# A change to a kernel

A Trainium2 kernel in raw Bass. Each change is traced through the code before it is run; then its result is given, and at the end why.

## The inputs

From the reference program:

~~~python
kernel_name = 'mk_pixart_resid_d2_seqx_r4_0a0f34'
~~~

The reference program's inputs, by name, type and shape:

~~~text
x: float32 [8, 256, 256]
ctx_1024: float32 [8, 120, 256]
condB_tau: float32 [8]
fside_BxS2_0: float32 [8, 120]
L0_xcond_Wq: float32 [256, 256]
L0_xcond_bq: float32 [256]
L0_xcond_Wk: float32 [256, 256]
L0_xcond_bk: float32 [256]
L0_xcond_Wv: float32 [256, 256]
L0_xcond_bv: float32 [256]
L0_xcond_Wo: float32 [256, 256]
L0_xcond_bo: float32 [256]
L0_ffn_ln1_g: float32 [256]
L0_ffn_ln1_b: float32 [256]
L0_ffn_ln2_g: float32 [256]
L0_ffn_ln2_b: float32 [256]
L0_ffn_wq: float32 [256, 256]
L0_ffn_bq: float32 [256]
L0_ffn_wk: float32 [256, 256]
L0_ffn_bk: float32 [256]
L0_ffn_wv: float32 [256, 256]
L0_ffn_bv: float32 [256]
L0_ffn_wo: float32 [256, 256]
L0_ffn_bo: float32 [256]
L0_ffn_gate_w: float32 [256, 8]
L0_ffn_gate_b: float32 [8]
L0_ffn_w1: float32 [8, 256, 1024]
L0_ffn_b1: float32 [8, 1024]
L0_ffn_w2: float32 [8, 1024, 256]
L0_ffn_b2: float32 [8, 256]
L1_xcond_Wq: float32 [256, 256]
L1_xcond_bq: float32 [256]
L1_xcond_Wk: float32 [256, 256]
L1_xcond_bk: float32 [256]
L1_xcond_Wv: float32 [256, 256]
L1_xcond_bv: float32 [256]
L1_xcond_Wo: float32 [256, 256]
L1_xcond_bo: float32 [256]
L1_ffn_Wc: float32 [256, 32, 4]
L1_ffn_bc: float32 [32, 4]
L1_ffn_W1: float32 [32, 4, 256, 32]
L1_ffn_b1: float32 [32, 4, 32]
L1_ffn_W2: float32 [32, 4, 256, 32]
L1_ffn_b2: float32 [32, 4, 256]
~~~

## The kernel

This version passes the check below. Parts that the changes do not touch are left out, as marked.

~~~python
from contextlib import ExitStack
import concourse.bass as bass
from concourse import mybir
from concourse.alu_op_type import AluOpType as ALU
F32 = mybir.dt.float32
BF = mybir.dt.bfloat16
I32 = mybir.dt.int32
U32 = mybir.dt.uint32
ACT = mybir.ActivationFunctionType
AX = mybir.AxisListType
NT = 16
NB = 8
CK = 120
CK2 = 2 * CK
CAP = 2048
NTILE = 23
EPS = 1e-5
QP = (0, 0, 0, 1, 1, 2)
KP = (0, 1, 2, 0, 1, 0)
T_KEYS = ((-3.01, -2.92, -2.8), (), (-3.03, -2.92, -2.8))
T_VALUES = -1.2
T_CROSS = (-3.7, -3.4, -2.95, -2.75, -2.5, -2.25)
T_SELF = (-3.95, -3.63, -3.61, -3.13, -2.78, -2.58, -2.33, -2.15)
EARLY = ((0, 0.213, 0.9), (0, 0.213, 0.9), (0, 0.35, 0.95))
T_MAX = ((-1.75, -0.312), (-1.57, -0.55), (-1.75, -0.312))
T_PROJECT = ((1.44, 1.57, 1.82, 2.56), (1.28, 1.36, 1.49, 1.66), (1.4, 1.5, 1.65, 2.03))
# ... lines 27 to 33 stand in the diff
T_WEIGHTS = (13.3, 13.5, 14.1, 14.3, 15.1, 15.3, 16.05)
V_BQ, V_BK = (0, 4, 8), (2, 6, 10)
V_G1, V_B1, V_G2, V_B2 = 12, 14, 16, 18
V_TAU, V_BC, V_BM1, V_BF1, V_GB = 20, 28, 29, 61, 125
C_DESC, C_K128, C_J, C_TIE, C_TRI, C_BASE, C_E, C_P, C_TOK = 0, 8, 24, 47, 79, 143, 151, 159, 160
def layer(n):
    return n // NB
def cross(n):
    return layer(n) != 1
def units(n):
    return 4 if cross(n) else 8
def place(n, u):
    hg = u if cross(n) else u // 2
    js = range(4) if cross(n) else (2 * (u % 2), 2 * (u % 2) + 1)
    return [(hg // 2, hg % 2, j) for j in js]
def pipeline(first, count, others):
# ... lines 50 to 52 left out
    def task(times, *segments):
        tasks.append([times, list(segments), 0])
    for n in range(first, first + count):
# ... lines 56 to 59 left out
        if cross(n):
# ... lines 61 to 63 left out
            task(at(T_CROSS), [("na", n, 0)], [("nb", n, 0)], [("zt", n)], [("qp", n)], [("qs", n)], [("qd", n), ("of", n)])
        else:
            task(at(T_SELF), [("na", n, 0)], [("nb", n, 1)], [("nb", n, 0)], [("zt", n)], [("qp", n)],
# ... lines 67 to 69 left out
        for qt in range(2):
            for u in range(per):
                segments.append(([("mh", n, 0)] if qt and u == 0 else []) + [("mx", n, qt * per + u)])
        segments += [[("mh", n, 1)], [("mt", n)]]
        task(at(even(2 * per + 3, *T_MAX[L])), *segments)
        task(at(T_PROJECT[L]), [("p0", n)], [("ps", n)], [("p1", n)], [("p2", n)])
        if L == 1:
            task(at(T_AFTER), [("xy", n), ("na", n, 2)], [("nb", n, 2), ("hs", n)], [("gt", n)], [("gl", n)], [("gr", n)],
                 [("gs", n)])
        if L == 2:
            task(at(T_FRONT), [("na", n, 3)], [("nb", n, 3)], [("ft", n)], [("fw", n)], [("fm", n)], [("fp", n)])
    for times, segments in others:
        task(times, *segments)
    tasks.sort(key=lambda t: t[0][0])
    out = []
    def sides(now):
        for t in tasks:
            times, segments, done = t
            while done < len(segments) and now >= times[min(done, len(times) - 1)]:
                out.extend(segments[done])
                done += 1
            t[2] = done
    for k in range(-60, 0):
        sides(k / 10)
    for n in range(first, first + count):
        m, U = n - first, units(n)
        for h in range(2 * U):
            if h % 2 == 0:
                out.append(("sc", n, h // 2))
            elif cross(n) and h > 1 or h % 4 == 1 and h > 1:
                out.append(("pv", n, h // 2 - 1))
            elif h == 1 and m and not cross(n - 1):
                out.append(("pv", n - 1, units(n - 1) - 1))
            sides(m + (h + 1) / (2 * U))
        if cross(n) or n + 1 == first + count:
            out.append(("pv", n, U - 1))
    for k in range(48):
        sides(count + k / 8)
    for t in tasks:
# ... lines 109 to 114 stand in the diff
        (T_LOADS, [[("ld", i)] for i in range(6)]),
        ((NB + 2.5,), [[("w3",)]]),
        (T_WEIGHTS, [[("ew", k)] for k in range(7)])])
    out += [("cnt",), ("fe", 0), ("fe", 1), ("fe", 2), ("ro", 0), ("fi", 0), ("ro", 1), ("own",)]
    for j in range(NTILE):
        out.append(("be", j))
        if j + 2 < NTILE:
            out.append(("ro", j + 2))
        if j + 1 < NTILE:
            out.append(("fi", j + 1))
        out.append(("se", j))
        if j in EARLY_KEYS:
            n = EARLY_KEYS[j]
            out += [("kp", n), ("ks", n), ("kr", n), ("kd", n)]
    out += [("a2",), ("tb", 2)]
    others = [([(0, 0.2, 0.9, b)[min(b, 3)] + t for t in (T_BEFORE[0], T_SUM.get(b, T_BEFORE[1]))], [[("bg", b)], [("ba", b)]])
# ... lines 131 to 141 stand in the diff
    for t in range(NT):
        if t + 1 < NT:
            out += [("tu", 2 * t + 2), ("tu", 2 * t + 3)]
        out.append(("cm", t))
    return out
STEPS = order()
def ordinals():
    no = {}
    for what, *key in STEPS:
        of = no.setdefault(what, {})
        of[tuple(key)] = len(of) + 1
    return no
# ... lines 154 to 159 stand in the diff
        users = list(users)
        for k, (step, left) in enumerate(users):
            self.of[step] = k % size
            self.free[step] = users[k - size][1] if k >= size else None
def bank_users():
    for what, *key in STEPS:
        s = (what, *key)
        if what in ("zt", "mx", "mt", "p1", "p2", "gt", "vp"):
            yield s, ({"zt": "z_turned", "mx": "max_done", "mt": "max_turned", "p1": "o_scaled", "p2": "resid",
                       "gt": "g_turned", "vp": "v_done"}[what], NO[what][tuple(key)])
        elif what in ("qp", "kp"):
            yield s, ("split_f", SPLIT[s] + 1)
        elif what == "gl":
            yield s, ("gate", 7 * (key[0] - 8) + 1)
        elif what == "gr":
            yield s, ("rank", 5 * (key[0] - 8) + 2)
        elif what == "ft":
            yield s, ("f_turned", 2 * (key[0] - 16) + 1)
        elif what == "fw":
            yield s, ("perm0", key[0] - 15)
        elif what == "fp":
            yield s, ("perm_turned", key[0] - 15)
        elif what == "cnt":
            yield s, ("rows_of", 1)
        elif what == "ro":
            yield s, ("zt_done", NO["ro"][tuple(key)])
        elif what == "e1":
            yield s, ("up", key[0] + 1)
        elif what == "e2":
            yield s, ("down", 8 * key[0] + key[1] + 1)
        elif what == "tu":
            yield s, ("turned_b" if key[0] % 2 else "turned_a", key[0] // 2 + 1)
SPLIT = {s: k for k, s in enumerate(s for s in STEPS if s[0] in ("qp", "kp"))}
UNIT = {s[1:]: k for k, s in enumerate(s for s in STEPS if s[0] == "sc")}
BANKS = Ring(3, bank_users())
def score_users():
    for what, *key in STEPS:
        s = (what, *key)
        if what == "sc":
            yield s, (("exp", UNIT[tuple(key)] + 1),)
# ... lines 200 to 206 stand in the diff
NORM = {s[1:]: k for k, s in enumerate(s for s in STEPS if s[0] == "na")}
NORMS = list(NORM)
HT = Ring(2, [(s, ("logits", s[1] - 7) if s[0] == "gt" else ("choice", s[1] - 15)) for s in STEPS if s[0] in ("gt", "ft")])
class Gate:
    def __init__(self, engine, sems):
        self.engine, self.sems, self.passed = engine, sems, {}
    def wait_ge(self, name, value):
        if self.passed.get(name, 0) < value:
            self.engine.wait_ge(self.sems[name], value)
            self.passed[name] = value
    def free(self, signal):
        if signal is not None:
            self.wait_ge(*signal)
# ... lines 220 to 222 left out
def key_slot(n):
    if cross(n):
        return n % NB // 2 % (4 if n < 16 else 3)
    return n % 4
def key_uses():
    sent, rows, before, last = {}, {}, {}, {}
    ns, nr = [0] * 4, [0] * 4
    for what, *key in STEPS:
        if what == "kd":
            n, k = key[0], key_slot(key[0])
# ... lines 233 to 235 left out
            before[n] = last.get((n < 16, k))
            last[n < 16, k] = n + 1 if cross(n) else n
    return sent, rows, before
KEY_SENT, KEY_ROWS, KEY_BEFORE = key_uses()
LOW = {(s[0][0] + "p", s[1]): k for k, s in enumerate(s for s in STEPS if s[0] in ("qs", "ks"))}
NB_AT = {s[1:]: k + 1 for k, s in enumerate(s for s in STEPS if s[0] == "nb")}
def twofold(n, i):
    return i == 0 and not cross(n)
def stats_done(k):
    return sum(6 if twofold(*s) else 5 for s in NORMS[:k])
# ... lines 246 to 248 left out
Z_STEPS = [s[1] for s in STEPS if s[0] == "zt"]
def build(nc, D, out, stack):
# ... lines 251 to 266 left out
    class Area:
        def __init__(self, start, end=nc.sbuf_usable_end):
            self.p, self.end = start, end
        def new(self, name, shape, dt=F32):
            t = at(name, shape, dt, self.p)
            self.p += size(shape, dt)
            assert self.p <= self.end, (name, self.p, self.end)
# ... lines 274 to 276 left out
    def over(ap, n, d):
        return ap.unsqueeze(d).broadcast_to([*ap.shape[:d], n, *ap.shape[d:]])
# ... lines 279 to 308 left out
    ctx = Area(r_end - 8192, r_end).new("ctx", [128, 2, NB * CK])
    kept_at = r_at - 2048
    kept = Area(kept_at, r_at)
    dsx, tb = kept.new("dsx", [3, NB * CK], BF), kept.ring("tb", 2, [128, 2, 8])
    class Attention:
        def __init__(self, tag):
            s, m = Area(s_at, kept_at), Area(r_at, r_end)
            self.ctx, self.dsx, self.tb = ctx, dsx, tb["ab".index(tag)]
# ... lines 317 to 336 left out
            if tag == "b":
                last = Area(far.p - 16 * CK2 * 2 - 8192, far.p - 8192)
                self.tke, self.rke = last.ring("tke", 2, [128, 2, CK2])
                self.spe = last.new("spe", [128, 3, 2 * CK2], BF)
# ... lines 341 to 347 left out
            assert m.p <= (r_end - 8192 if tag == "a" else r_at + 73728)
# ... lines 349 to 389 left out
    G = Area(r_at).new("G", [128, 2, 128, 64])
# ... lines 391 to 394 left out
    pT = fz.new("pT", [128, NT, 128], BF)
# ... lines 396 to 398 left out
    c2 = ta.new("c2", [128, 2, 128])
    Tmp = ta.ring("etmp", 4, [128, 8, 64])
    R = Area(r_at).new("R", [128, 2, 64, 128])
    Yn = Area(s_at).ring("Yn", 4, [128, 2, 256])
    names = ("idb va delta tb na nb split_m v_done max_done mh recip o_scaled resid gate rank cnt rows_of own mid_b "
             "ysum back fz perm sorted_b up down turned_b added "
             "z_turned split_f max_turned exp u_copied g_turned zt_done mid_a f_turned perm0 perm_turned sorted_a "
             "relu turned_a mhalf ohb0 rs split_r split_l offset xy y0 fr fl bd0 "
             "z_t proj v_t mx mt sc pv p1 p2 gt logits gr table ztr up_mm down_mm ft choice pt gp e1 e2 turn comb "
# ... lines 408 to 411 left out
    names += ["d_o0", "d_o1", "d_l0", "d_l1"] + [f"d_{w}_{t}" for w in ("ones", "sel") for t in "ab"]
    names += ["d_ones_c", "d_delta", "d_ctx", "d_dsx"]
    sems = {name: stack.enter_context(nc.semaphore(f"s_{name}")) for name in names}
    def vcol(i):
        return vec[:, i:i + 1]
    def bank(*step):
        return MB[BANKS.of[step]]
    def pair(*step):
        return PS[PAIRS.of[step]]
# ... lines 421 to 448 left out
    def ended(n):
        return "pv", UNIT[n, units(n) - 1] + 1
# ... lines 451 to 453 left out
    def norm_io(n, i):
        b = n % NB
        xs = [x[:, t, :] for t in (2 * b, 2 * b + 1)]
        ys = [y[:, t, :] for t in (2 * b, 2 * b + 1)]
        if i == 0:
            ready = ((f"d_x{b}", 16), ("resid", NO["p2"].get((n - 8,), 0)), ("back", b + 1))[layer(n)]
        else:
            ready = ("resid", NO["p2"].get((n,), 0))
        if (i == 0 and cross(n)) or i == 1:
            z = att(n).z[z_of(n) % 2]
            dst = [z[:, k, :] for k in range(2)]
        elif i == 3:
            dst = [Yz[b % 2][:, k, :] for k in range(2)]
        else:
            dst = ys
        return (ys if i == 2 else xs), dst, ready
    def normed(n):
        return "nb", NB_AT[n, 0 if cross(n) else 1]
    def tensor(e):
        g = Gate(e, sems)
        def z_turn(n):
            z, b = att(n).z[z_of(n) % 2], bank("zt", n)
# ... lines 476 to 478 left out
            for tt in range(2):
                for k in range(2):
                    i = e.transpose(b[:, 256 * k + 128 * tt:256 * k + 128 * tt + 128], z[:, tt, 128 * k:128 * k + 128], idf[:, :])
            i.then_inc(sems["z_t"], 1)
        def project_in(what, n):
            A, W, b = att(n), LW[layer(n)], bank(what, n)
            w = W.q if what == "qp" else W.k
            if what == "kp" and cross(n):
                rhs, cols = A.ctx[:, :, CK * (n % NB):CK * (n % NB) + CK2], CK2
# ... lines 488 to 498 left out
        def values_in(n):
            A, W, b = att(n), LW[layer(n)], bank("vp", n)
            if cross(n):
                lhs, m = [A.ctx[:, :, CK * (n % NB):CK * (n % NB) + CK]], CK
# ... lines 503 to 512 left out
        def maxima(n, u):
            A, b = att(n), bank("mx", n, u)
# ... lines 515 to 528 left out
        def max_turn(n):
            A, b = att(n), bank("mt", n)
# ... lines 531 to 536 left out
        def scores(n, u):
            A, ps = att(n), pair("sc", n, u)
# ... lines 539 to 543 left out
            for m, (half, gg, j) in enumerate(place(n, u)):
                for kt in range(tiles):
                    c, h = 256 * (tiles * m + kt), 2 * (4 * gg + j) + half
                    i = e.matmul(ps[0:keys, c:c + 256], K[0:101, h, keys * kt:keys * kt + keys], Q[0:101, h, :],
                                 start=True, stop=True)
            i.then_inc(sems["sc"], 1)
        def values(n, u):
# ... lines 551 to 559 left out
            for kt in range(tiles):
                for k, (p, m, (half, gg, j)) in enumerate(heads):
# ... lines 562 to 564 left out
                    if kt == tiles - 1 and k >= 4 - tiles:
                        i.then_inc(sems["pv"], 1)
        def sums_out(n):
            A, b = att(n), bank("p1", n)
            g.wait_ge(f"d_sel_{tag(n)}", 16)
            g.wait_ge("recip", 5 * count("p0", n))
            g.free(BANKS.free["p1", n])
            for k in range(4):
                i = e.matmul(b[:, 128 * k:128 * k + 128], A.sel[:, k, :], A.Lp[n % 2][:, :], start=True, stop=True)
            i.then_inc(sems["p1"], 1)
        def project_out(n):
            o, W, b = att(n).O[n % 2], LW[layer(n)], bank("p2", n)
            g.wait_ge("o_scaled", count("p1", n))
            g.free(BANKS.free["p2", n])
            for tt in range(2):
                for half in range(2):
                    i = e.matmul(b[:, 256 * tt:256 * tt + 256], o[:, half, 128 * tt:128 * tt + 128], W.o[:, half, :],
                                 start=half == 0, stop=half == 1)
            i.then_inc(sems["p2"], 1)
        def gate_turn(n):
            b = bank("gt", n)
            g.wait_ge("nb", NB_AT[n, 2])
            g.free(BANKS.free["gt", n])
            for tt in range(2):
                for k in range(2):
                    i = e.transpose(b[:, 256 * k + 128 * tt:256 * k + 128 * tt + 128],
                                    y[:, 2 * (n % NB) + tt, 128 * k:128 * k + 128], idf[:, :])
            i.then_inc(sems["gt"], 1)
        def gate_logits(n):
            b, h = bank("gl", n), hT[HT.of["gt", n]]
# ... lines 595 to 597 left out
            for tt in range(2):
                for k in range(2):
                    i = e.matmul(b[:, 8 * tt:8 * tt + 8], h[:, k, 128 * tt:128 * tt + 128], gw[:, k, :], start=k == 0, stop=k == 1)
            i.then_inc(sems["logits"], 1)
        def gate_rank(n):
            b, o = bank("gr", n), ohb[n % 2]
# ... lines 604 to 608 left out
            for tt in range(2):
                i = e.matmul(b[:, 8 * tt + 8:24], lo[:, 1, :], over(o[:, tt, :], 2 - tt, 1), start=False, stop=tt == 1)
            i.then_inc(sems["gr"], 1)
        def table():
            b = bank("cnt")
# ... lines 614 to 616 left out
        def tile_in(j):
            b = bank("ro", j)
# ... lines 619 to 624 left out
        def tile_up(j):
            ps, zz, w = pair("fi", j), mzT[j % 2], w1[j % 3]
# ... lines 627 to 632 left out
            for h in range(2):
                for f in range(4 * h, 4 * h + 4):
                    for k in range(2):
                        i = e.matmul(ps[:, 128 * f:128 * f + 128], w[:, k, 128 * f:128 * f + 128], zz[:, k, :],
# ... lines 637 to 647 left out
        def front_turn(n):
            b, zz = bank("ft", n), Yz[n % 2]
            g.wait_ge("nb", NB_AT[n, 3])
            g.free(BANKS.free["ft", n])
            for tt in range(2):
                for k in range(2):
                    i = e.transpose(b[:, 256 * k + 128 * tt:256 * k + 128 * tt + 128], zz[:, tt, 128 * k:128 * k + 128], idf[:, :])
            i.then_inc(sems["ft"], 1)
        def front_choice(n):
            b, h = bank("fw", n), hT[HT.of["ft", n]]
            g.wait_ge("d_wc", 16)
            g.wait_ge("f_turned", 2 * (n - 16) + 1)
            g.free(BANKS.free["fw", n])
            for k in range(2):
                i = e.matmul(b[:, 0:256], wc[:, k, :], h[:, k, :], start=k == 0, stop=k == 1)
            i.then_inc(sems["choice"], 1)
        def perm_turn(n):
            b, p = bank("fp", n), n - 16
            g.wait_ge("perm", 3 * (p + 1))
            g.free(BANKS.free["fp", n])
            for tt in range(2):
                i = e.transpose(b[:, 128 * tt:128 * tt + 128], perm[:, 8 * p + 4 * tt:8 * p + 4 * tt + 4, :], idf[:, :])
            i.then_inc(sems["pt"], 1)
        def sort(b, k):
            ps, done = pair("gp", b, k), 4 * (count("gp", b, k) - 1)
            g.wait_ge("perm_turned", b + 1)
            g.wait_ge("f_turned", 2 * (b + 1))
            g.wait_ge("fz", b + 1)
# ... lines 676 to 697 stand in the diff
                    s = 4 * (8 * b + q) + j
                    for k in range(2):
                        i = e.matmul(m[32 * j:32 * j + 32, 64 * q:64 * q + 64], v1[:, k, s, :], G[:, k, s, :],
                                     start=k == 0, stop=k == 1)
            i.then_inc(sems["e1"], 1)
        def sets_down(b, q):
            m, bd = bank("e2", b, q), BD[b % 2]
            g.wait_ge(f"d_v2{(0, 1, 2, 0)[b]}", 32 if b in (0, 3) else 16)
            g.wait_ge("relu", b + 1)
            g.free(BANKS.free["e2", b, q])
            for k in range(2):
                i = e.matmul(m[:, 256 * k:256 * k + 256], v2[:, 8 * b + q, 128 * k:128 * k + 128], bd[:, q, :, :],
                             start=True, stop=True)
            i.then_inc(sems["e2"], 1)
        def turn(m):
            b = bank("tu", m)
            g.wait_ge("down", 32)
            g.free(BANKS.free["tu", m])
            for n in range(2):
                for k in range(2):
                    i = e.transpose(b[:, 256 * n + 128 * k:256 * n + 128 * k + 128], R[:, k, 2 * m + n, :], idf[:, :])
            i.then_inc(sems["turn"], 1)
        def combine(t):
            ps = pair("cm", t)
# ... lines 722 to 725 left out
            for j in range(4):
                m, n = 2 * t + j // 2, j % 2
                i = e.matmul(ps[32 * j:32 * j + 32, 0:256], perm[:, 2 * m + n, :], Yn[m % 4][:, n, :], start=True, stop=True)
            i.then_inc(sems["comb"], 1)
        does = {"zt": z_turn, "qp": lambda n: project_in("qp", n), "kp": lambda n: project_in("kp", n), "vp": values_in,
                "mx": maxima, "mt": max_turn, "sc": scores, "pv": values, "p1": sums_out, "p2": project_out,
                "gt": gate_turn, "gl": gate_logits, "gr": gate_rank, "cnt": table, "ro": tile_in, "fi": tile_up,
                "se": tile_down, "ft": front_turn, "fw": front_choice, "fp": perm_turn, "gp": sort,
                "e1": sets_up, "e2": sets_down, "tu": turn, "cm": combine}
        for what, *key in STEPS:
            if what in does:
                does[what](*key)
    def scalar(e):
        g = Gate(e, sems)
        def turned(b, dst, step, scale=None, bias=None):
            if scale is None:
                return e.activation(dst[:, :, :], b[:, :].rearrange("p (k n) -> p k n", k=2), ACT.Identity)
            g.wait_ge("d_vec", 16)
            for k in range(2):
                i = e.activation(dst[:, k, :], b[:, 256 * k:256 * k + 256], ACT.Identity, bias=vcol(bias + k),
                                 scale=vcol(scale + k))
            return i
        def z_turn(n):
# ... lines 749 to 757 left out
            turned(bank("zt", n), att(n).zT[k % 2], n, *norm).then_inc(sems["z_turned"], 1)
        def project_in(what, n):
            A, b, k, L = att(n), bank(what, n), SPLIT[what, n], layer(n)
# ... lines 761 to 772 left out
            for dst in (hi, f32):
                if dst is f32:
                    g.wait_ge("split_r", k - 1)
                    g.wait_ge("delta", 4)
                for half in range(2):
                    src = b[:, 256 * half:256 * half + cols]
                    if what == "qp" and cross(n):
                        i = e.activation(dst[:, half, :], src, ACT.Identity, bias=A.tb[:, half, n % NB:n % NB + 1],
                                         scale=vcol(V_TAU + n % NB))
                    else:
                        i = e.activation(dst[:, half, :], src, ACT.Identity,
                                         bias=vcol((V_BQ if what == "qp" else V_BK)[L] + half))
            i.then_inc(sems["split_f"], 1)
        def max_turn(n):
# ... lines 787 to 789 left out
            e.activation(att(n).mT[n % 2][:, :], bank("mt", n)[0:32, 0:256], ACT.Identity).then_inc(sems["max_turned"], 1)
        def scores(n, u):
            unit = UNIT[n, u]
            keys, p, ps = CK if cross(n) else 128, att(n).P[unit % 3], pair("sc", n, u)
            g.wait_ge("sc", unit + 1)
            g.wait_ge("pv", unit - 2)
            e.activation(p[0:keys, :], ps[0:keys, :], ACT.Exp, scale=0.25).then_inc(sems["exp"], 1)
        def values(n, u):
            half, gg, j = place(n, u)[-1]
            if (gg, j) == (1, 3):
                g.wait_ge("pv", UNIT[n, u] + 1)
# ... lines 801 to 803 left out
                e.activation(att(n).Ub[n % 2][:, :, half, :], U[:, :].rearrange("p (g q) -> p g q", g=2),
                             ACT.Identity).then_inc(sems["u_copied"], 1)
        def gate_turn(n):
            g.wait_ge("gt", n - 7)
            g.free(HT.free["gt", n])
            turned(bank("gt", n), hT[HT.of["gt", n]], n, V_G2, V_B2).then_inc(sems["g_turned"], 1)
        def tile_in(j):
            b = bank("ro", j)
            g.wait_ge("ztr", j + 1)
            g.wait_ge("up_mm", 2 * (j - 1))
            for k in range(2):
                i = e.activation(mzT[j % 2][:, k, :], b[:, 128 * k:128 * k + 128], ACT.Identity, bias=vcol(V_B2 + k),
                                 scale=vcol(V_G2 + k))
            i.then_inc(sems["zt_done"], 1)
        def tile_turn(j):
# ... lines 819 to 822 left out
            for f in range(4):
                i = e.activation(mdT[j % 2][:, f, :], pair("fi", j)[:, 128 * f:128 * f + 128], ACT.Relu,
                                 bias=vec[:, bass.ds(v * 8 + (V_BF1 + f), 1)])
            i.then_inc(sems["mid_a"], 1)
        def front_turn(n):
            b = n - 16
            g.wait_ge("ft", b + 1)
            g.free(HT.free["ft", n])
            turned(bank("ft", n), hT[HT.of["ft", n]], n).then_inc(sems["f_turned"], 1)
            e.activation(z01[:, two(b), 0, :], Yz[n % 2][:, :, :], ACT.Identity).then_inc(sems["f_turned"], 1)
        def front_choice(n):
            b = n - 16
            g.wait_ge("choice", b + 1)
            e.activation(perm[:, 8 * b:8 * b + 8, :], bank("fw", n)[:, 0:256].rearrange("p (n t) -> p n t", t=32),
                         ACT.Identity, bias=vcol(V_BC)).then_inc(sems["perm0"], 1)
        def perm_turn(n):
# ... lines 839 to 851 stand in the diff
            g.wait_ge("up", b + 1)
            for j in range(4):
                i = e.activation(BD[b % 2][32 * j:32 * j + 32, :, j, :], Tmp[b][32 * j:32 * j + 32, :, :], ACT.Relu)
            i.then_inc(sems["relu"], 1)
        def turn(m):
            if m % 2 == 0:
                g.wait_ge("p2", 24)
                g.wait_ge("comb", m // 2 - 1)
                g.wait_ge("turn", m + 1)
                e.activation(Yn[m % 4][:, :, :], bank("tu", m)[:, :].rearrange("p (n d) -> p n d", n=2),
                             ACT.Identity).then_inc(sems["turned_a"], 1)
        does = {"zt": z_turn, "qp": lambda n: project_in("qp", n), "kp": lambda n: project_in("kp", n), "mt": max_turn,
                "sc": scores, "pv": values, "gt": gate_turn, "ro": tile_in, "be": tile_turn,
                "ft": front_turn, "fw": front_choice, "fp": perm_turn, "gc": sort, "e1": sets_up, "tu": turn}
        for what, *key in STEPS:
            if what in does:
                does[what](*key)
    def vector(e):
# ... lines 870 to 895 left out
        def norm_stats(n, i):
            k = NORM[n, i]
            r = k % 3
            src, _, ready = norm_io(n, i)
            done = stats_done(k)
            g.wait_ge(*ready)
            if k >= 3:
                g.wait_ge("nb", applied(k - 3))
            for t in range(2):
                e.bn_stats(st[r][:, t, :], src[t]).then_inc(sems["na"], 1)
            for t in range(2):
                g.wait_ge("na", done + 1 + t)
                e.bn_aggr(mv[r][:, t, :], st[r][:, t, :]).then_inc(sems["na"], 1)
            g.wait_ge("na", done + 4)
            e.tensor_scalar(ve[r][:, 0:2], mv[r][:, 0:2, 1], EPS, None, ALU.add).then_inc(sems["na"], 1)
            if twofold(n, i):
                e.tensor_scalar(ve[r][:, 2:4], mv[r][:, 0:2, 1], 1.0 + EPS, EPS * EPS, ALU.mult, ALU.add
                                ).then_inc(sems["na"], 1)
        def norm_apply(n, i):
            k = NORM[n, 0 if i == 1 else i]
            r = k % 3
            src, dst, _ = norm_io(n, i)
# ... lines 918 to 926 left out
            for t in range(2):
                w = 2 + t if i == 1 else t
                o = e.tensor_scalar(dst[t], src[t], mv[r][:, t, 0:1], rs[r][:, w:w + 1], ALU.subtract, ALU.mult)
            o.then_inc(sems["nb"], 1)
# ... lines 931 to 935 left out
        def values_in(n):
            A, W, b = att(n), LW[layer(n)], bank("vp", n)
# ... lines 938 to 942 left out
            for kt in range(tiles):
                i = e.tensor_tensor(A.Va[n % 4][0:m, kt, :, 0:32:2],
                                    b[0:m, 256 * kt:256 * kt + 256].rearrange("p (h r) -> p h r", r=16),
                                    W.bv[0:m, :].rearrange("p (h r) -> p h r", r=16), ALU.add)
            i.then_inc(sems["v_done"], 1)
        def maxima(n, u):
            A, b = att(n), bank("mx", n, u)
# ... lines 950 to 969 left out
        def sums_split(n):
            l, parts, k = att(n).Lr[n % 2], att(n).Lp[n % 2], 5 * (count("p0", n) - 1)
            g.wait_ge("recip", k + 1)
            g.wait_ge("p1", count("p1", n) - 2)
# ... lines 974 to 980 left out
        def sums_out(n):
            o = att(n).O[n % 2]
            g.wait_ge(f"d_o{n % 2}", 16 * (n // 2 + 1))
            g.wait_ge("p1", count("p1", n))
            e.tensor_tensor(o[:, :, :], o[:, :, :], bank("p1", n)[:, :].rearrange("p (h q) -> p h q", h=2),
                            ALU.mult).then_inc(sems["o_scaled"], 1)
        def project_out(n):
            res = (x if cross(n) else y)[:, two(n % NB), :]
            g.wait_ge("offset", count("of", n))
            g.wait_ge("p2", count("p2", n))
            e.tensor_tensor(res, res, bank("p2", n)[:, :].rearrange("p (t d) -> p t d", t=2),
                            ALU.add).then_inc(sems["resid"], 1)
        def gate_logits(n):
# ... lines 994 to 997 left out
            e.tensor_tensor(lg, bank("gl", n)[:, 0:16].rearrange("p (t e) -> p t e", e=8),
                            over(vec[:, V_GB:V_GB + 8], 2, 1), ALU.add).then_inc(sems["gate"], 1)
# ... lines 1000 to 1002 left out
            e.tensor_tensor(lg, lg, over(mx[:, :], 8, 2), ALU.is_equal).then_inc(sems["gate"], 1)
            g.wait_ge("gate", k + 3)
            e.tensor_tensor(lg, lg, over(cst[:, C_DESC:C_DESC + 8], 2, 1), ALU.mult).then_inc(sems["gate"], 1)
# ... lines 1006 to 1008 left out
            e.tensor_tensor(lg, lg, over(mx[:, :], 8, 2), ALU.is_equal).then_inc(sems["gate"], 1)
# ... lines 1010 to 1013 left out
        def gate_rank(n):
            b, lg, k = n - 8, oh[:, two(n - 8), :], 5 * (n - 8)
            old = carry[(b - 1) % 2][:, :] if b else cst[:, C_BASE:C_BASE + 8]
            m = bank("gr", n)
            g.wait_ge("gr", b + 1)
            g.wait_ge("rank", k)
            e.tensor_tensor(rk[:, :, :], m[:, 0:16].rearrange("p (t e) -> p t e", e=8), over(old, 2, 1),
                            ALU.add).then_inc(sems["rank"], 1)
            e.tensor_tensor(carry[b % 2][:, :], m[:, 16:24], old, ALU.add).then_inc(sems["rank"], 1)
# ... lines 1023 to 1025 left out
            e.tensor_reduce(posf[:, two(b)], rk[:, :, :], AX.X, ALU.add).then_inc(sems["rank"], 1)
            g.wait_ge("rank", k + 4)
            e.tensor_copy(pos[:, two(b)], posf[:, two(b)]).then_inc(sems["rank"], 1)
        def table():
            p = cst[:, C_P:C_P + 1]
            g.wait_ge("p2", 16)
# ... lines 1032 to 1035 left out
            e.tensor_tensor(cmp_[:, :, :], over(cnt[:, :], 16, 2), over(cst[:, C_K128:C_K128 + 16], 8, 1),
                            ALU.is_gt).then_inc(sems["cnt"], 1)
            g.wait_ge("cnt", 2)
            e.tensor_reduce(nt[:, :], cmp_[:, :, :], AX.X, ALU.add).then_inc(sems["cnt"], 1)
            g.wait_ge("cnt", 3)
            e.tensor_tensor(tri[:, :, :], over(nt[:, :], 8, 1), cst[:, C_TRI:C_TRI + 64].rearrange("p (a b) -> p a b", a=8),
                            ALU.mult).then_inc(sems["cnt"], 1)
            g.wait_ge("cnt", 4)
            e.tensor_reduce(binc[:, :], tri[:, :, :], AX.X, ALU.add).then_inc(sems["cnt"], 1)
            g.wait_ge("cnt", 5)
            e.tensor_tensor(bex[:, :], binc[:, :], nt[:, :], ALU.subtract).then_inc(sems["cnt"], 1)
            e.tensor_tensor(tej[:, :, :], over(binc[:, :], NTILE, 1), over(cst[:, C_J:C_J + NTILE], 8, 2),
                            ALU.is_le).then_inc(sems["cnt"], 1)
            g.wait_ge("cnt", 7)
            e.tensor_reduce(tef[:, :], tej[:, :, :], AX.X, ALU.add).then_inc(sems["cnt"], 1)
# ... lines 1051 to 1056 left out
            e.tensor_reduce(col[:, 0:1], ep[:, :], AX.X, ALU.add).then_inc(sems["cnt"], 1)
# ... lines 1058 to 1064 left out
            e.tensor_reduce(col[:, 1:2], ep[:, :], AX.X, ALU.add).then_inc(sems["cnt"], 1)
            e.tensor_scalar(col[:, 2:3], col[:, 0:1], CAP / 128, p, ALU.mult, ALU.add).then_inc(sems["cnt"], 1)
# ... lines 1067 to 1073 left out
            e.tensor_copy(rows_of[:, :], bank("cnt")[:, 0:NTILE]).then_inc(sems["rows_of"], 1)
        def own_rows():
# ... lines 1076 to 1079 left out
            e.tensor_tensor(rka[:, :, :], oh[:, :, :], over(offs[:, :], NT, 1), ALU.mult).then_inc(sems["own"], 1)
            g.wait_ge("own", 3)
            e.tensor_reduce(own[:, :], rka[:, :, :], AX.X, ALU.add).then_inc(sems["own"], 1)
            g.wait_ge("own", 4)
            e.tensor_tensor(posf[:, :], posf[:, :], own[:, :], ALU.add).then_inc(sems["own"], 1)
# ... lines 1085 to 1088 left out
        def tile_turn(j):
# ... lines 1090 to 1093 left out
            for f in range(4, 8):
                i = e.tensor_scalar(mdT[j % 2][:, f, :], pair("fi", j)[:, 128 * f:128 * f + 128],
                                    vec[:, bass.ds(expert[j] * 8 + (V_BF1 + f), 1)], 0.0, ALU.add, ALU.max)
            i.then_inc(sems["mid_b"], 1)
        def tile_down(j):
# ... lines 1099 to 1101 left out
            e.tensor_tensor(yt[j % 3][:, :], U[:, 0:256], b2[:, bass.ds(expert[j], 1), :], ALU.add).then_inc(sems["ysum"], 1)
        def back(b):
            g.wait_ge(f"d_g{b}", 32)
            for n in (2 * b, 2 * b + 1):
                i = e.tensor_tensor(x[:, n, :], x[:, n, :], y[:, n, :], ALU.add)
            i.then_inc(sems["back"], 1)
        def front_choice(n):
            b = n - 16
            g.wait_ge("fr", b + 1)
            e.tensor_copy(z01[:, two(b), 1, :], Yz[n % 2][:, :, :]).then_inc(sems["fz"], 1)
        def front_max(n):
            b = n - 16
            pc = perm[:, 8 * b:8 * b + 8, :]
            g.wait_ge("perm0", b + 1)
            e.tensor_tensor(pc, pc, over(cst[:, C_TIE:C_TIE + 32], 8, 1), ALU.add).then_inc(sems["perm"], 1)
            g.wait_ge("perm", 3 * b + 1)
# ... lines 1118 to 1130 stand in the diff
            g.wait_ge("e1", b + 1)
            e.tensor_tensor(Tmp[b][:, :, :], bank("e1", b)[:, :].rearrange("p (q n) -> p q n", q=8),
                            over(vec[:, V_BM1 + 8 * b:V_BM1 + 8 * b + 8], 64, 2), ALU.add).then_inc(sems["up"], 1)
        def sets_down(b, q):
            s = 4 * (8 * b + q)
# ... lines 1136 to 1143 stand in the diff
                g.wait_ge("turn", m + 1)
                e.tensor_copy(Yn[m % 4][:, :, :], bank("tu", m)[:, :].rearrange("p (n d) -> p n d", n=2)
                              ).then_inc(sems["turned_b"], 1)
        def combine(t):
            g.wait_ge("comb", t + 1)
            e.tensor_tensor(x[:, t, :], x[:, t, :], pair("cm", t)[:, 0:256], ALU.add).then_inc(sems["added"], 1)
        does = {"in": copy_in, "a0": ones_and_delta, "a2": second_attention, "tb": query_bias,
                "na": norm_stats, "nb": norm_apply, "qs": lambda n: split_mid("qp", n), "ks": lambda n: split_mid("kp", n),
                "vp": values_in, "mx": maxima, "mh": max_split, "p0": sums_inverse, "ps": sums_split, "p1": sums_out, "p2": project_out,
                "gl": gate_logits, "gr": gate_rank, "cnt": table, "own": own_rows, "be": tile_turn,
                "se": tile_down, "ba": back, "fw": front_choice, "fm": front_max, "gc": sort, "e1": sets_up,
                "e2": sets_down, "tu": turn, "cm": combine}
        for what, *key in STEPS:
            if what in does:
                does[what](*key)
    def gpsimd(e):
# ... lines 1160 to 1167 left out
        def norm_stats(n, i):
# ... lines 1169 to 1171 left out
            if k >= 3:
                g.wait_ge("nb", applied(k - 3))
            g.wait_ge("na", stats_done(k + 1))
# ... lines 1175 to 1190 left out
        def offset(n):
            res = (x if cross(n) else y)[:, two(n % NB), :]
            g.wait_ge(f"d_W{layer(n)}", 16)
            g.wait_ge("nb", max(NB_AT[n, 0], normed(n)[1]))
            e.tensor_tensor(res, res, over(LW[layer(n)].bo, 2, 1), ALU.add).then_inc(sems["offset"], 1)
        def add_y(n):
            b = n - 8
            g.wait_ge("resid", count("p2", n))
            e.tensor_tensor(x[:, two(b), :], x[:, two(b), :], y[:, two(b), :], ALU.add).then_inc(sems["xy"], 1)
# ... lines 1200 to 1221 left out
            g.wait_ge("own", 6)
            for i in range(3):
                g.wait_ge(f"d_y{i}", 16 * len(range(i, NTILE, 3)))
            for n in (2 * b, 2 * b + 1):
                e.indirect_dma_start(y[:, n, :], None, yb, slots(n)).then_inc(sems[f"d_g{b}"], 16)
        def front_turn(n):
            b = n - 16
            zz = Yz[n % 2]
            g.wait_ge("ft", b + 1)
            g.wait_ge("f_turned", 2 * (b + 1))
            e.tensor_tensor(zz[:, :, :], zz[:, :, :], z01[:, two(b), 0, :], ALU.subtract).then_inc(sems["fr"], 1)
        def front_choice(n):
            b = n - 16
# ... lines 1235 to 1242 stand in the diff
                "kp": lambda n: split_rest("kp", n), "qs": lambda n: split_low("qp", n), "ks": lambda n: split_low("kp", n),
                "of": offset, "xy": add_y, "gs": scatter, "cnt": table, "fe": fetch, "ro": tile_in, "bg": gather_back,
                "ft": front_turn, "fw": front_choice, "ex": clear}
        for what, *key in STEPS:
            if what in does:
                does[what](*key)
    def sync(e):
        g = Gate(e, sems)
        def load_x(i):
            e.dma_start(x[:, two(i), :], xv[:, two(i), :]).then_inc(sems[f"d_x{i}"], 16)
        def load_weights(L):
            e.dma_start(LW[L].all[:, :], D[f"W{L}"]).then_inc(sems[f"d_W{L}"], 16)
        def first_loads(_):
# ... lines 1256 to 1303 left out
        def send(what, n):
# ... lines 1305 to 1307 left out
            if what == "q":
                dst, products, done, before = att(n).Qs[n % 4], QP, sems[f"d_q{n % 4}"], n - 4 if n >= 4 else None
            else:
                dst = (att(n).Kx if cross(n) else att(n).Ks)[key_slot(n)]
                products, done, before = KP, sems[f"d_k{key_slot(n)}"], KEY_BEFORE[n]
# ... lines 1313 to 1315 left out
            for i, p in enumerate(products):
                e.dma_start(dst[16 * i:16 * i + 16, :, 0:cols], b3[p]).then_inc(done, 16)
        def key_rows(n):
# ... lines 1319 to 1322 left out
            if cross(n):
                g.wait_ge("d_dsx", 48)
                dst, src = att(n).Kx[key_slot(n)], over(att(n).dsx[:, CK * (n % NB):CK * (n % NB) + CK2], 16, 1)
            else:
                dst, src = att(n).Ks[key_slot(n)], ones[3:6, 0:4096].rearrange("p (h n) -> p h n", h=16)
            e.dma_start(dst[96:99, :, :], src).then_inc(sems[f"d_r{key_slot(n)}"], 16)
# ... lines 1329 to 1333 left out
        def values(n, u):
            A = att(n)
            half, gg, j = place(n, u)[-1]
            if (half, gg, j) == (1, 1, 3):
                ub = A.Ub[n % 2]
                g.wait_ge("p2", n - 1)
# ... lines 1340 to 1344 left out
        def third_weights():
            g.wait_ge("p2", 8)
# ... lines 1347 to 1349 left out
        def rows_out(n):
            g.wait_ge("nb", NB_AT[n, 2])
# ... lines 1352 to 1370 left out
        def table():
            tile_weights(0)
            g.wait_ge("d_i", 16)
            tile_weights(1)
            g.wait_ge("p2", 16)
            g.wait_ge("offset", 16)
            e.dma_start(b2[:, :, :], D["b2"]).then_inc(sems["d_b2"], 16)
            tile_weights(2)
            first_rows()
        def tile_down(j):
            g.wait_ge("ysum", j + 1)
            e.dma_start(yb[128 * j:128 * j + 128, :], yt[j % 3][:, :]).then_inc(sems[f"d_y{j % 3}"], 16)
        def tile_up(j):
            if j + 2 < NTILE and j > 0:
                tile_weights(j + 2)
        def choice_weights():
# ... lines 1387 to 1392 stand in the diff
        def last_weights():
            g.wait_ge("p2", 24)
# ... lines 1395 to 1402 stand in the diff
            if t % 2:
                g.wait_ge("added", t + 1)
                e.dma_start(ov[:, t - 1:t + 1, :], x[:, t - 1:t + 1, :]).then_inc(sems["d_out"], 16)
        does = {"in": first_loads, "a0": first_attention, "a2": second_attention, "sl": selection, "ld": loads, "qd": lambda n: send("q", n),
                "kd": lambda n: send("k", n), "kr": key_rows, "mt": max_rows, "pv": values, "w3": third_weights,
                "hs": rows_out, "ew": expert_weights, "cnt": table, "fi": tile_up, "se": tile_down, "wc": choice_weights,
                "wt": set_weights, "ex": last_weights, "cm": combine}
        for what, *key in STEPS:
            if what in does:
                does[what](*key)
        g.wait_ge("d_out", 128)
    with nc.Block() as block:
        block.tensor(tensor)
        block.scalar(scalar)
# ... lines 1417 to 1422 left out
def _layouts(i):
# ... lines 1424 to 1444 left out
    for n in ("L0_xcond", "L0_ffn", "L1_xcond"):
        if n == "L0_ffn":
            sets.append((i[n + "_wq"], i[n + "_wk"], i[n + "_wv"], i[n + "_wo"],
                         i[n + "_bq"], i[n + "_bk"], i[n + "_bv"], i[n + "_bo"]))
        else:
            sets.append((i[n + "_Wq"].T, i[n + "_Wk"].T, i[n + "_Wv"].T, i[n + "_Wo"].T,
# ... lines 1451 to 1476 left out
    A["c2"] = np.ascontiguousarray(i["L1_ffn_b2"].reshape(128, 2, 128).transpose(2, 1, 0))
# ... lines 1478 to 1501 left out
~~~

## The check

Each version is built for the chip and then run in the instruction-level simulator with its race detector on. The run must end, and the outputs must be finite and agree with the reference within bounds. A version can fail by a data race, a semaphore race, a deadlock, NaN or inf, wrong values, a read of memory that it has not written, or a refusal by the build. The simulator fills memory that was never written with NaN and refuses most reads of bytes that still belong to an earlier tile.

## Change 1, to the kernel above

~~~diff
--- before.py
+++ after.py
@@ -27,7 +27,6 @@
 EARLY_KEYS = {4: 16, 9: 18}
 T_AFTER = (1.75, 2.0, 2.2, 2.35, 2.6, 2.7)
 T_FRONT = (2.1, 2.35, 2.6, 2.85, 3.1, 3.35)
-T_GATHER = (-0.0149, 0.25)
 T_BEFORE = (-4.8, -3.95)
 T_SUM = {1: -3.57, 2: -3.8}
 T_LOADS = (-3.2, -1.5, -0.5, 0.5, 1.0, 1.6)
@@ -109,6 +108,23 @@
         for s in t[1][t[2]:]:
             out.extend(s)
     return out
+def last_order():
+    def gp(b, k):
+        return ("gp", b, k)
+    def gc(b, k, t):
+        return ("gc", b, k, t)
+    out = [("p2", 22), gp(0, 0), gc(0, 0, 0), gc(0, 0, 1), ("fm", 21), gp(0, 1), gc(0, 1, 0), gc(0, 1, 1), ("wt",),
+           ("na", 22, 3), ("fp", 21), ("p0", 23), ("ps", 23), ("nb", 22, 3), gp(1, 0), gc(1, 0, 0), gp(1, 1), ("p1", 23),
+           ("ft", 22), gc(1, 0, 1), gc(1, 1, 0), ("p2", 23), gc(1, 1, 1), gp(2, 0), gc(2, 0, 0), ("na", 23, 3), gc(2, 0, 1),
+           gp(2, 1), gc(2, 1, 0), ("fw", 22), ("nb", 23, 3), gc(2, 1, 1), gp(3, 0), gc(3, 0, 0), ("ft", 23), ("fm", 22),
+           gc(3, 0, 1), ("fw", 23), gp(3, 1), gc(3, 1, 0), ("fp", 22), gc(3, 1, 1), ("fm", 23), gp(4, 0), gc(4, 0, 0),
+           gc(4, 0, 1), ("fp", 23), gp(4, 1), gc(4, 1, 0), gc(4, 1, 1)]
+    for b in range(5, NB):
+        for k in range(2):
+            out += [gp(b, k), gc(b, k, 0), gc(b, k, 1)]
+    return out
+def copy_on(b, k, t):
+    return "a" if t == 0 or (k == 0 and b % 2 == 0) else "b"
 def order():
     out = [("in", 0), ("a0",), ("tb", 0)]
     out += pipeline(0, 16, [
@@ -131,11 +147,11 @@
               for b in range(NB)]
     others.append(([NB + 0.05], [[("wt",)]]))
     others.append(([-0.2, 0.6], [[("sl",)], [("wc",)]]))
-    for b in range(NB):
-        t = max(NB + T_GATHER[0] + T_GATHER[1] * b, b + T_FRONT[-1] + 0.1)
-        others.append(([t, t + T_GATHER[1] / 2], [[("gp", b, 0), ("gc", b, 0, 0), ("gc", b, 0, 1)],
-                                                  [("gp", b, 1), ("gc", b, 1, 0), ("gc", b, 1, 1)]]))
-    out += pipeline(16, 8, others)
+    steps = pipeline(16, 8, others)
+    end = steps.index(("pv", 23, 3)) + 1
+    last = last_order()
+    assert sorted(steps[end:]) == sorted(s for s in last if s[0] not in ("gp", "gc"))
+    out += steps[:end] + last
     out += [("ex",)] + [("e1", b) for b in range(4)]
     out += [("e2", b, q) for b in range(4) for q in range(8)]
     out += [("tu", 0), ("tu", 1)]
@@ -154,6 +170,8 @@
 NO = ordinals()
 def count(what, *key):
     return NO[what][key]
+def copies(engine, b, k):
+    return sum(copy_on(*s[1:]) == engine for s in STEPS if s[0] == "gc" and s[1:3] <= (b, k))
 class Ring:
     def __init__(self, size, users):
         self.of, self.free = {}, {}
@@ -200,7 +218,7 @@
         elif what == "fi":
             yield s, (("mid_a", key[0] + 1), ("mid_b", key[0] + 1))
         elif what == "gp":
-            yield s, (("sorted_a" if key[1] == 0 else "sorted_b", 2 * key[0] + 2),)
+            yield s, tuple((f"sorted_{w}", copies(w, key[0], key[1])) for w in "ab")
         elif what == "cm":
             yield s, (("added", key[0] + 1),)
 PAIRS = Ring(2, score_users())
@@ -676,22 +694,24 @@
             g.wait_ge("fl", b + 1)
             for signal in PAIRS.free["gp", b, k] or ():
                 g.free(signal)
-            for r in range(4):
-                if r >= 2:
-                    g.wait_ge("gp", done + r - 1)
+            for pair_of in ((0, 1), (2, 3)):
+                if pair_of[0]:
+                    g.wait_ge("gp", done + 2)
                 for tt in range(2):
                     t = 2 * b + tt
                     for part in range(3):
                         z = z2[:, t, :] if part == 2 else z01[:, t, part, :]
-                        i = e.matmul(ps[:, 512 * (r % 2) + 256 * (r // 2) + 128 * tt:][:, 0:128],
-                                     z[32 * r:32 * r + 32, 128 * k:128 * k + 128], pT[32 * r:32 * r + 32, t, :],
-                                     start=part == 0, stop=part == 2)
-                i.then_inc(sems["gp"], 1)
+                        for r in pair_of:
+                            i = e.matmul(ps[:, 512 * (r % 2) + 256 * (r // 2) + 128 * tt:][:, 0:128],
+                                         z[32 * r:32 * r + 32, 128 * k:128 * k + 128], pT[32 * r:32 * r + 32, t, :],
+                                         start=part == 0, stop=part == 2)
+                            if (tt, part) == (1, 2):
+                                i.then_inc(sems["gp"], 1)
         def sets_up(b):
             m = bank("e1", b)
             g.wait_ge("d_v1", 16)
-            g.wait_ge("sorted_a", 16)
-            g.wait_ge("sorted_b", 16)
+            g.wait_ge("sorted_a", copies("a", 7, 1))
+            g.wait_ge("sorted_b", copies("b", 7, 1))
             g.free(BANKS.free["e1", b])
             for q in range(8):
                 for j in range(4):
@@ -839,13 +859,13 @@
             g.wait_ge("pt", n - 15)
             e.activation(pT[:, two(n - 16), :], bank("fp", n)[:, 0:256].rearrange("p (t s) -> p t s", t=2),
                          ACT.Identity).then_inc(sems["perm_turned"], 1)
-        def sort(b, k, c):
-            if k == 0:
+        def sort(b, k, t):
+            if copy_on(b, k, t) == "a":
                 g.wait_ge("gp", 4 * count("gp", b, k))
                 g.wait_ge("pv", len(UNIT))
-                dst = G[:, k, :, 8 * b:8 * b + 8].rearrange("p s (t a c) -> p c a t s", a=2, c=2)
-                src = pair("gp", b, k)[:, :].rearrange("p (c a t s) -> p c a t s", c=2, a=2, t=2)
-                e.activation(dst[:, c], src[:, c], ACT.Identity).then_inc(sems["sorted_a"], 1)
+                dst = G[:, k, :, 8 * b + 4 * t:8 * b + 4 * t + 4].rearrange("p s (a c) -> p s a c", a=2)
+                src = pair("gp", b, k)[:, :].rearrange("p (c a t s) -> p t s a c", c=2, a=2, t=2)[:, t]
+                e.activation(dst, src, ACT.Identity).then_inc(sems["sorted_a"], 1)
         def sets_up(b):
             g.wait_ge("bd0", 2)
             g.wait_ge("e2", 8 * (b - 1))
@@ -1118,13 +1138,13 @@
             e.tensor_reduce(gmx[:, :], pc, AX.X, ALU.max).then_inc(sems["perm"], 1)
             g.wait_ge("perm", 3 * b + 2)
             e.tensor_tensor(pc, pc, over(gmx[:, :], 32, 2), ALU.is_equal).then_inc(sems["perm"], 1)
-        def sort(b, k, c):
-            if k == 1:
+        def sort(b, k, t):
+            if copy_on(b, k, t) == "b":
                 g.wait_ge("gp", 4 * count("gp", b, k))
                 g.wait_ge("pv", len(UNIT))
-                dst = G[:, k, :, 8 * b:8 * b + 8].rearrange("p s (t a c) -> p c a t s", a=2, c=2)
-                src = pair("gp", b, k)[:, :].rearrange("p (c a t s) -> p c a t s", c=2, a=2, t=2)
-                e.tensor_copy(dst[:, c], src[:, c]).then_inc(sems["sorted_b"], 1)
+                dst = G[:, k, :, 8 * b + 4 * t:8 * b + 4 * t + 4].rearrange("p s (a c) -> p s a c", a=2)
+                src = pair("gp", b, k)[:, :].rearrange("p (c a t s) -> p t s a c", c=2, a=2, t=2)[:, t]
+                e.tensor_copy(dst, src).then_inc(sems["sorted_b"], 1)
         def sets_up(b):
             g.wait_ge("p2", 24)
             g.wait_ge("offset", 24)
@@ -1136,8 +1156,8 @@
             g.wait_ge("d_c2", 16)
             g.wait_ge("e1", 4)
             g.wait_ge("e2", 8 * b + q + 1)
-            e.tensor_tensor(R[:, :, :, s:s + 4].rearrange("p k n s -> p k s n"), bank("e2", b, q)[:, :].rearrange("p (k s n) -> p k s n", k=2, s=4),
-                            over(c2[:, :, s:s + 4], 64, 3), ALU.add).then_inc(sems["down"], 1)
+            e.tensor_tensor(R[:, :, :, s:s + 4], bank("e2", b, q)[:, :].rearrange("p (k s n) -> p k n s", k=2, s=4),
+                            over(c2[:, :, s:s + 4], 64, 2), ALU.add).then_inc(sems["down"], 1)
         def turn(m):
             if m % 2:
                 g.wait_ge("comb", m // 2 - 1)
@@ -1235,8 +1255,8 @@
             g.wait_ge("fz", b + 1)
             e.tensor_tensor(z2[:, two(b), :], Yz[n % 2][:, :, :], z01[:, two(b), 1, :], ALU.subtract).then_inc(sems["fl"], 1)
         def clear():
-            g.wait_ge("sorted_a", 16)
-            g.wait_ge("sorted_b", 16)
+            g.wait_ge("sorted_a", copies("a", 7, 1))
+            g.wait_ge("sorted_b", copies("b", 7, 1))
             for b in BD:
                 e.memset(b[:, :, :, :], 0.0).then_inc(sems["bd0"], 1)
         does = {"in": constants, "ld": loads, "na": norm_stats, "qp": lambda n: split_rest("qp", n),
@@ -1387,6 +1407,7 @@
             e.dma_start(wc[:, :, :], D["wc"]).then_inc(sems["d_wc"], 16)
         def set_weights():
             g.wait_ge("pv", len(UNIT))
+            g.wait_ge("d_o1", 16 * 12)
             e.dma_start(v1[:, :, :, :], D["v1"]).then_inc(sems["d_v1"], 16)
             for q in (0, 24):
                 e.dma_start(v2[:, q:q + 8, :], D["v2"][:, q:q + 8, :]).then_inc(sems["d_v20"], 16)
@@ -1395,8 +1416,9 @@
             g.wait_ge("offset", 24)
             g.wait_ge("v_done", count("vp", 23))
             e.dma_start(c2[:, :, :], D["c2"]).then_inc(sems["d_c2"], 16)
-            g.wait_ge("sorted_a", 16)
-            g.wait_ge("sorted_b", 16)
+            g.wait_ge("sorted_a", copies("a", 7, 1))
+            g.wait_ge("sorted_b", copies("b", 7, 1))
+            g.wait_ge("e1", 4)
             for b in (1, 2):
                 e.dma_start(v2[:, 8 * b:8 * b + 8, :], D["v2"][:, 8 * b:8 * b + 8, :]).then_inc(sems[f"d_v2{b}"], 16)
         def combine(t):
~~~

### Trace

1. The hunks in order.
 - `T_GATHER` goes.
 - `last_order()` fixes by hand the steps after `("pv", 23, 3)`. `copy_on` names the engine of each sort copy.
 - `order()` replaces the tail of the pipeline and asserts equality of the sets.
 - `copies(engine, b, k)` counts copies. The `gp` release in `PAIRS` uses it with both `sorted_a` and `sorted_b`.
 - PE `sort` interleaves row tiles (0,1), then (2,3). `sets_up` waits for new totals.
 - ScalarE and VectorE `sort` split by token tile `t` instead of bank `c`.
 - `sets_down` changes the dimension order of its R write.
 - `clear` takes new totals.
 - `set_weights` adds a `d_o1` wait. `last_weights` adds an `e1` wait.

2. Does the assertion hold? The last `sides` before `("pv",23,3)` runs at 8.0. Taking `at` as n-16 plus the time (its definition is left out), the steps above 8.0 are:
 - p2 22 (8.03) and wt (8.05);
 - fm 21 (8.1) and fp 21 (8.35);
 - na, nb, ft, fw, fm, fp of 22 (8.1 to 9.35) and of 23 (9.1 to 10.35);
 - p0, ps, p1, p2 of 23 (8.4, 8.5, 8.65, 9.03).
 That is 20 steps. `last_order` without gp and gc lists p2 22, fm 21, wt, na 22, fp 21, p0 23, ps 23, nb 22, p1 23, ft 22, p2 23, na 23, fw 22, nb 23, ft 23, fm 22, fw 23, fp 22, fm 23, fp 23, also 20 and the same set. The bg/ba tasks end near 7+3.05-8, well before, if their unseen offset is like the others. The assertion closes.

3. Does any engine wait for a step later in STEPS?
 - na 22 follows p2 22 and na 23 follows p2 23, so `resid` is met.
 - ft follows nb, fw follows ft, fm follows fw and fp follows fm, for both 22 and 23.
 - gp(b) waits for `perm_turned` b+1, `f_turned` 2(b+1), `fz` and `fl` b+1. gp(4) needs fp 20 (time 7.35, before the tail). gp(5) needs fp 21, and gp(6) and gp(7) need fp 22 and 23. All precede gp(5,0).
 - HT: ft 23 needs `choice` of 21, whose fw ran at 7.85.
 - BANKS releases come from consumers in the same steps, in list order, and per-kind order (21, 22, 23) is kept.
 No cycle appears.

4. Are the copy counts right? `copies` sums gc steps with `s[1:3] <= (b,k)`, so gc must run in lexicographic order. The list gives (0,0,0),(0,0,1),(0,1,0),(0,1,1),(1,0,0), gp(1,1), (1,0,1),(1,1,0),(1,1,1),(2,0,0) and so on, which is lexicographic.
 - At (0,0): both copies on "a", so a=2, b=0, and `wait_ge` with 0 is skipped.
 - At (0,1): a=3, b=1. At (1,0): a=4, b=2.
 - At (7,1): a = 16+4 = 20, b = 12, total 32 of 16×2 copies.
 gp(2,0) reuses the pair of gp(1,0) and waits for a≥4 and b≥2, which includes gc(1,0,1). gp(1,1) takes gp(0,1)'s pair, with a≥3 and b≥1. One engine alone increments each semaphore, in program order. The first `cm` steps inherit gp(7,0) and gp(7,1), both counted.

5. PE sort. `done = 4*(count-1)`. The first trip has r=0 in bank 0 columns 0:256 and r=1 in bank 1. Each increments once, at (tt, part) = (1,2), so gp = done+2. Then `g.wait_ge("gp", done + 2)` precedes r=2 (bank 0) and r=3 (bank 1).
 Row tiles 0 and 1 run together, but in different banks. The Trainium skill's PSUM page forbids different row tiles in one bank at once; the wait separates r=0 from r=2 and r=1 from r=3. At the end gp = done+4, which the consumers wait for.

6. Does the interleave spoil the accumulation bits? In bank 0 the groups run tt=0 parts 0,1,2, then tt=1 parts 0,1,2, one group open at a time. Bank 1 is the same for r=1. A `start` clears bits, not data, so finished columns stay. It closes.

7. Copy mapping. PSUM column = 512c + 256a + 128t + s with r = 2a+c. The source `"p (c a t s) -> p t s a c"[:, t]` gives p, s, a, c. The destination is `G[p,k,s,8b+4t+2a+c]`. Previously `(t a c)` gave 8b+4t+2a+c as well. Shapes [128,128,2,2] agree, three free dimensions each. The output is in SBUF, so the PSUM write rule does not apply.
 Scalar writes 8b..8b+3 and vector 8b+4..8b+7, disjoint. Both still wait for `pv` at `len(UNIT)`, as G overlays attention memory.

8. Two engines on one pair. For k=1 or odd b, `copy_on` sends t=0 to ScalarE and t=1 to VectorE. Each copy reads c=0 and c=1, both banks of the pair, and each waits only for the same `gp` and `pv` values. Nothing orders one read against the other.
 The PSUM page says ScalarE-read with VectorE-read in one bank and quadrant raises `PSUM_COLLISION` on the chip. The passing code kept them apart: `tile_turn` gives ScalarE columns below 512 and VectorE those above, and the old sort gave whole pairs to one engine.
 The check, however, is the simulator with its race detector. Two reads of disjoint columns conflict in no data sense. Whether the detector counts read against read as a bank conflict is not shown by any printed line. This stays open as the main risk.

9. Bytes G feeds forward. `sets_up` waits for a≥20 and b≥12, hence every copy. `clear` and `last_weights` use the same totals; all gp matmuls have finished by then, so pT and z are free.

10. `set_weights`: the added `g.wait_ge("d_o1", 16 * 12)` is on sync. Vector's `sums_out` waits `16*(n//2+1)` = 192 on `d_o1` for n=23. The DMA belongs to sync's `values` at pv(23,3), earlier in its stream (the line itself is left out). The value 192 is a full total, so it is reachable and unambiguous. It only makes v1 later; wt still follows p2 22.

11. `last_weights` waits for `e1` 4 while `ex` precedes the e1 steps. PE's e1 needs `d_v1` (issued at wt), the sorted totals and banks. e1(3) needs `up` 1 from vector, which waits for `p2` 24, `offset` 24 and e1. None of these needs a later sync DMA; `c2` is issued before the wait. `d_v21` is needed only by e2, after all four e1. No deadlock.

12. `sets_down`: R slice [128,2,64,4] in order k,n,s. The source `"p (k s n) -> p k n s"` has the same shape. `over(c2[:, :, s:s+4], 64, 2)` gives [128,2,64,4]. Values match the old form, and `e1` 4 still guards R over G.

13. Norm and Yz slots. nb 22 rewrites Yz[0], last used by n=20; nb 23 rewrites Yz[1], last used by n=21. Both have ft and fw before the tail. The waits in nb are left out, but the relative order of those steps is unchanged.

14. Weighing. Order, counts, layouts and new waits all close. The riskiest access is the simultaneous ScalarE and VectorE read of both banks of a pair. In data terms `gp` at 4·count closes it against PE, and the two `PAIRS.free` signals close it against the next writer. Only a read-against-read bank check would fail it, as a PSUM bank conflict. The forecast is a pass, with that conflict as the alternative.

Verdict before the run: it passes the check (chance of passing: 71 in 100).

### Result

The version failed with a data race.

~~~text
PsumBankConflict: PSUM bank conflict (core 0): DVE READ(PS0) and the earlier Activation READ(PS0) both use PSUM bank 0, partitions 0-31, and nothing orders them: the earlier instruction is Activation instruction #572 and engine DVE is only synchronized with Activation instructions through #568.
Prior Instruction I-8594 : ACT Activation wait:S[s_gp]>=8 out=[dt.float32@G_194_set+8192:[[16384, 128], [64, 128], [1, 4]]] in=[dt.float32@PS0_set:[[1024, 128], [1, 128], [256, 2], [512, 2]], 0, 1, 0] func=ActivationFunctionType.Identity  update:S[s_sorted_a]++1
Current Instruction I-11991 : DVE TensorCopy wait:S[s_pv]>=128 out=[dt.float32@G_194_set+8196:[[16384, 128], [64, 128], [1, 4]]] in=[dt.float32@PS0_set+128:[[1024, 128], [1, 128], [256, 2], [512, 2]]]  update:S[s_sorted_b]++1
~~~

## Trying a fix

Step 8 found it: the ACT read (`s_gp`>=8, #572) and the DVE read (PS0+128) are `gc(0,1,0)` and `gc(0,1,1)`; DVE knows ACT only through #568. VectorE must wait for ScalarE's copy; a `sorted_a` wait keeps the split by `t` and covers every split pair.

~~~diff
--- before.py
+++ after.py
@@ -1141,4 +1141,5 @@
         def sort(b, k, t):
             if copy_on(b, k, t) == "b":
+                g.wait_ge("sorted_a", copies("a", b, k))
                 g.wait_ge("gp", 4 * count("gp", b, k))
                 g.wait_ge("pv", len(UNIT))
~~~

For (0,1) the wait is `sorted_a` >= 3, which counts ScalarE's copy of that pair; for (7,1) it is 20. ScalarE alone raises the count, in order, and its copy precedes VectorE's in STEPS without waiting for it, so no cycle appears. The next writer still waits for both counts. What remains is a fault hidden behind this one, in the reordered tail or the `R` writes; both traced clean, so a pass is likely. Chance of passing: 83 in 100.

The patched version passed the check.

The passing run confirms step 8's cause; it was simulated, not run on a chip. The patch cures the fault: VectorE's copy starts only after ScalarE's copy of the same pair. It gives up the overlap of those two copies and keeps the split by `t`. Another place is `copy_on`, giving whole pairs to one engine at the cost of the split. For `cm`, the forecast's next-writer claim rests partly on left-out lines.

## Why change 1 failed

The rule, from the message and the skill's PSUM page, is that two engines on one bank and quadrant must be ordered, even for reads of disjoint columns. Before the change, `if k == 0` and `if k == 1` kept each pair's copies on one engine.

A chip would be harmed when the reads overlap: the page measured such reads as a collision, in which the readers mostly get wrong data.

The trace in hindsight. The forecast went wrong at the end of step 8 and in step 14. Step 8 found the exact pair of reads and cited the page, then wrote "Two reads of disjoint columns conflict in no data sense" and left the matter open. By the page that sentence is false on a chip, where colliding reads can return wrong data. Step 14 weighed it as a pass. The printed `copy_on`, the `[:, t]` source and the two equal `gp` waits, with the page's rule, were enough to call the pair a fault. The patched version keeps all three and adds the missing wait.

Step 2 has a slip: for b = 7 the printed `(0, 0.2, 0.9, b)[min(b, 3)] + t` with -3.95 gives 3.05, not "7+3.05-8", and that offset is printed. Its conclusion stands. Step 7 says that ScalarE writes 8b..8b+3 and VectorE the rest; for k = 0 and even b, `copy_on` gives both copies to ScalarE, which writes all eight, so the writes are still disjoint. Step 10 says that the added wait only makes `v1` later; the `v2` loads in `set_weights` come after it as well. The copy totals, 20 and 12, recount correctly.

To carry over. When two of TensorE, ScalarE and VectorE use the same PSUM tensor, map each engine's access pattern to banks and quadrants. If two engines touch one bank and quadrant and nothing orders them, directly or through other waits, treat it as a fault even when both only read and the columns are disjoint.
